# A change to a kernel

A Trainium2 kernel in raw Bass. Each change is traced through the code before it is run; then its result is given, and at the end why.

## The inputs

From the reference program:

~~~python
kernel_name = 'mk_vit_tower_d1_tok_img256_r4_ca8fe8'
~~~

The reference program's inputs, by name, type and shape:

~~~text
x: float32 [16, 1, 224, 224]
L0_tok_W: float32 [64, 64]
L0_tok_b: float32 [64]
L0_attn_Wk: float32 [64, 64]
L0_attn_Wq: float32 [64, 64]
L0_attn_Wv: float32 [64, 64]
L0_attn_Wlr: float32 [64, 1]
L0_attn_blr: float32 [1]
L0_attn_Ws: float32 [2, 64, 64]
L0_attn_bs: float32 [2, 64]
L0_ffn_ln1_w: float32 [64]
L0_ffn_ln2_w: float32 [64]
L0_ffn_wq: float32 [64, 64]
L0_ffn_wk: float32 [32, 64]
L0_ffn_wv: float32 [32, 64]
L0_ffn_wo: float32 [64, 64]
L0_ffn_router_w: float32 [8, 64]
L0_ffn_w1: float32 [8, 170, 64]
L0_ffn_w2: float32 [8, 64, 170]
L0_ffn_w3: float32 [8, 170, 64]
~~~

## The kernel

This version passes the check below. Parts that the changes do not touch are left out, as marked.

~~~python
from contextlib import ExitStack
import numpy as np
import concourse.bass as bass
from concourse import mybir
F32 = mybir.dt.float32
F32R = mybir.dt.float32r
BF16 = mybir.dt.bfloat16
ALU = mybir.AluOpType
ACT = mybir.ActivationFunctionType
AX = mybir.AxisListType
IMAGES = 16
SIDE = 28
TOK = SIDE * SIDE
TP = 112
NT = TOK // TP
D = 64
PATCH = 8
NH, NKV, HD = 4, 2, 16
QK = (NH + NKV) * HD
# ... lines 20 to 30 left out
Q_ROWS = 96
# ... lines 32 to 37 left out
C_FOLD = C_DEN + 128
C_LOW64 = C_FOLD + 64
C_LOW32 = C_LOW64 + 1
C_MAXROW = C_LOW32 + 1
C_RANK = C_MAXROW + NH
C_HALF = C_RANK + NT * NE
C_ALL = C_HALF + NT
def shape_constants():
# ... lines 46 to 48 left out
    for out in range(3):
        for r in range(128):
            part, d = (r % 64) // 16, r % 16
            src = (out * 2 + r // 64) * HD + d
# ... lines 53 to 59 left out
    for r in range(128):
        c[32 * (r // 32) + HD, C_DEN + r // 32] = 1
    c[:, C_FOLD:C_FOLD + 64] = np.concatenate([np.eye(64), np.eye(64)])
    c[64:, C_LOW64] = -1
    c[32:64, C_LOW32] = -1
    for h in range(NH):
# ... lines 66 to 68 left out
    inv = 1.0 / 10000.0 ** (np.arange(0, HD, 2, dtype=np.float32) / HD)
    freqs = np.outer(np.arange(TOK, dtype=np.float32), inv)
    emb = np.concatenate([freqs, freqs], -1)
    sign = np.where(np.arange(HD) < HD // 2, -1, 1).astype(np.float32)
    cos = np.tile(np.cos(emb).T, (NH + NKV, 1))
    sin = np.tile((np.sin(emb) * sign).T, (NH + NKV, 1))
# ... lines 75 to 81 left out
class Steps:
    def __init__(self, eng, sem):
        self.eng, self.sem, self.start, self.n, self.base = eng, sem, 0, 0, 0
    def round(self, i, per):
        self.n, self.base = 0, self.start + i * per
    def link(self, ins):
        self.n += 1
        ins.then_inc(self.sem, 1)
        self.eng.wait_ge(self.sem, self.base + self.n)
def vit_block(nc, A):
    ctx = ExitStack()
    with ctx:
# ... lines 94 to 98 left out
        rope = sb("rope", [QK, 2, TOK])
        sel = sb("sel", [128, 6, 128], F32R)
# ... lines 101 to 112 left out
        NA = 2 * QK + NKV * HD
# ... lines 114 to 124 left out
        wo = sb("wo", [128, D])
        hx_store = nc.dram_tensor("hx_store", (TP, IMAGES, 2 * NT * D), F32, kind="Internal").ap()
        gacc = sb("gacc", [D + 1, 2, D])
        gtmp = sb("gtmp", [D + 1, 2, D])
        pv = sb("pv", [128, TOK])
        patch = pv[0:D + 1, :]
# ... lines 131 to 144 left out
        h2_held, x2_held = sb("h2_held", [TP, NT, D]), sb("x2_held", [TP, NT, D])
        rest = sb("rest", [TP, NT, D])
        sq2 = sb("sq2", [TP, NT, D])
        st2 = sb("st2", [TP, 8, NT])
        xd2 = sb("xd2", [TP, NT, 2, D])
        xd = sb("xd", [TP, NT, 2, D])
        xh = sb("xh", [128, TOK], F32R)
        xs = sb("xs", [128, TOK], F32R)
        xm = sb("xm", [128, TOK], F32R)
        xmh = sb("xmh", [128, TOK], F32R)
        qk = sb("qk", [QK, TOK])
        qkh = sb("qkh", [QK, TOK], F32R)
        qkl = sb("qkl", [QK, TOK], F32R)
        qx = sb("qx", [Q_ROWS, NH, TOK], F32R)
        kx = sb("kx", [Q_ROWS, NKV, TOK], F32R)
        v1 = sb("v1", [TP, NT, NKV, 32])
        mx = sb("mx", [TP, NT, 32])
        pt = sb("pt", [128, 2, NH, TOK])
        mraw = pt[:].rearrange("p a h n -> p (a h n)")[:, 0:2 * PAIRS * PAIR_W]
        rden = sb("rden", [TP, NT, NH])
        ke2 = sb("ke2", [TP, NT, D + 2])
        yn = sb("yn", [128, TOK])
        qk_sin = yn[0:QK, :]
        rt = sb("rt", [TP, 8, NT, NE])
        wt = sb("wt", [TP, NT, 40])
        wth = xmh[0:40, :]
# ... lines 171 to 181 left out
        for s in range(2):
            hid = [hh[0:TP, k // 3, k % 3, :].rearrange("p (t f) -> p t f", f=D) for k in range(6)]
            IM.append(Image(
                patch=(patch, yn[0:D + 1, :])[s], hx_row=(hx_row, hx_b)[s],
                h=(h_in, hx_b[:, 0:NT * D].rearrange("p (t f) -> p t f", f=D))[s],
                x1=(x1, hx_b[:, NT * D:].rearrange("p (t f) -> p t f", f=D))[s],
                xt=(xt[:], cols(xd))[s], at=(at[:], cols(xd2))[s],
# ... lines 189 to 191 left out
                dz=(dz[:], rows(su, 1))[s], dz1=(dz1[:], rows(bw, 0))[s], st=(st, st2)[s], bank=4 * s))
        P = ctx.enter_context(nc.psum_tensor("P", [128, 8, BANK], F32))
        flat = P[:, :, :].rearrange("p b n -> p (b n)")
        def tiles(b):
            return P[0:TP, b, 0:NT * D].rearrange("p (t f) -> p t f", f=D)
        def tok_cols(c):
            t0, t1 = CHUNKS[c]
            return slice(t0 * TP, t1 * TP)
# ... lines 200 to 208 stand in the diff
                next(stages[which], None)
# ... lines 210 to 244 stand in the diff
            sig1 keys_saved alr_ready si1_ready slope1_ready a1_ready values_read z2_ps sig2 si2_ready
            slope2_ready dz2_ready da_ps dz1_ready grad_ps dve_steps grads_summed pool_steps""".split()
        S1 = [{n: sem(f"{n}_{s}") for n in in_first} for s in range(2)]
        def first_pass(eng, image):
# ... lines 249 to 255 stand in the diff
                             (wk_t[:], A["wk_t"]), (wq_t[:], A["wq_t"]), (w1l_t[:], A["w1l_t"]), (ws[:], A["ws"]),
                             (wproj[:, 64:193], A["wproj"]), (wqproj[:, D:], A["wqp"]),
                             (araw[0:64, :], A["attnw"]), (araw[64:128, :], A["attnw"]),
# ... lines 259 to 261 left out
                             (w2[:], A["w2"]), (wo[:], A["wo"])):
                sp.dma_start(dst, src).then_inc(S["loaded"], 16)
            with sp.Fori(0, IMAGES // 2) as r:
# ... lines 265 to 272 left out
            for s in range(2):
                sp.wait_ge(S1[s]["hx_stored"], 16 * (IMAGES // 2) + 16)
# ... lines 275 to 279 left out
            def result_out(i):
                sp.wait_ge(S["out_ready"], i + 2)
# ... lines 282 to 284 left out
            with sp.Fori(0, IMAGES - 3) as i:
                result_out(i)
                hx_in(i + 3)
            for i in range(IMAGES - 3, IMAGES):
                result_out(i)
            sp.wait_ge(S["out_sent"], 16 * IMAGES + 16)
        N_LOADS = 19
        @block.gpsimd
        def _(pool):
            setting = Steps(pool, S["pool_set"])
            settings = [(v1[:], 0.0), (mx[:], 0.0), (wt[:], 0.0), (gacc[:], 0.0),
                        (kx[64:96, :, :].bitcast(F32), 1.0), (wproj[:, 193:194], 0.0),
                        (v1[:, :, :, HD:HD + 1], 1.0)]
# ... lines 298 to 305 left out
            def image(r, s):
# ... lines 307 to 310 left out
                for layer, (given, out, done) in enumerate((("si1_ready", m.sp1, "slope1_ready"),
# ... lines 312 to 314 left out
                    nc.gpsimd.tensor_tensor(out, m.si, m.sg, ALU.mult).then_inc(S["pool_steps"], 1)
                    nc.gpsimd.tensor_tensor(m.sq, m.si, m.sg, ALU.add).then_inc(S["pool_steps"], 1)
# ... lines 317 to 324 left out
            def memory(i):
# ... lines 326 to 330 left out
            def prepare(i):
                pool.wait_ge(S["xd_ps"], 2 * i + 1)
                pool.sem_inc(S["waited"], 1)
                nc.gpsimd.memset(qx[64:96, :, :].bitcast(F32), 0.0).then_inc(S["qx_zero"], 1)
                pool.wait_ge(S["qx_zero"], i + 1)
                yield
            def maxima(i):
                yield
            def scores(i):
                for n, (kb, q0, q1) in enumerate(PIECES):
                    if q0 == kb * TP:
                        for hp in range(2):
                            pool.wait_ge(S["exp_done"], i * 22 + 2 * n + hp + 1)
                            pool.sem_inc(S["waited"], 1)
                            d = pt[0:TP, kb % 2, 2 * hp:2 * hp + 2, kb * TP:(kb + 1) * TP]
                            nc.gpsimd.affine_select(out=d, in_=d, compare_op=ALU.is_ge, fill=0.0, base=0,
                                                    pattern=[[0, 2], [1, TP]], channel_multiplier=-1
# ... lines 348 to 361 stand in the diff
                        if p == 0:
                            pool.sem_inc(S["waited"], 1)
                            ins = nc.gpsimd.tensor_copy(zacc[:, cols], zz[:, g % 2, 0:w])
                        else:
                            ins = nc.gpsimd.tensor_tensor(zacc[:, cols], zacc[:, cols], zz[:, g % 2, 0:w], ALU.add)
                        ins.then_inc(S["z_added"], 1)
                        pool.wait_ge(S["z_added"], 8 * j + g + 1)
                    yield
            second_pass(pool, memory, prepare, maxima, scores, after, experts)
        @block.tensor
        def _(pe):
            mm = nc.tensor.matmul
            def transposes(src, rows, b, ready):
                pe.sem_inc(S["waited"], 1)
                for c, (t0, t1) in enumerate(CHUNKS):
                    for t in range(t0, t1):
                        last = nc.tensor.transpose(P[0:rows, b + c, (t - t0) * TP:(t - t0 + 1) * TP],
                                                   src(t), ident[0:TP, 0:TP])
                    last.then_inc(ready, 1)
            pe.wait_ge(S["loaded"], 16 * N_LOADS)
            pe.wait_ge(S["set_done"], 1)
            mm(P[0:D, 0, 0:D], wk_t[:], ws[0:D, 0, :], start=True, stop=True).then_inc(S["wz0_ps"], 1)
            pe.wait_ge(S["wproj_ready"], 1)
            def tiled(b, lhs, rhs, ready):
                for t in range(NT):
                    last = mm(P[0:TP, b, t * D:(t + 1) * D], lhs(t), rhs, start=True, stop=True)
                last.then_inc(ready, 1)
            def image(r, s):
# ... lines 390 to 394 left out
                tiled(b, lambda t: m.patch[:, tile(t)], tokw[:], S["h_ps"])
# ... lines 396 to 400 left out
                for t in range(NT):
                    o = b * BANK + t * 256
                    last = mm(flat[0:TP, o:o + 194], m.xt[:, tile(t)], wproj[:], start=True, stop=True)
# ... lines 404 to 409 left out
                tiled(b + 2, lambda t: m.at[:, tile(t)], ws[:, 1, :], S["z2_ps"])
# ... lines 411 to 413 left out
                for t in range(NT):
                    mm(P[0:D + 1, b + 3, 256 + D:256 + 2 * D], m.a1[:, t, 0:D + 1], m.dz[:, t, :],
# ... lines 416 to 418 left out
                tiled(b + 2, lambda t: m.xt[0:D, tile(t)], w1l_t[:], S["da_ps"])
# ... lines 420 to 422 left out
                for t in range(NT):
                    last = mm(P[0:D + 1, b + 3, 256:256 + D], m.ke[:, t, 0:D + 1], m.dz1[:, t, :],
# ... lines 425 to 429 left out
            mm(P[0:D, 0, 0:D], wq_t[:], nws[0:D, 0, :], start=True, stop=True).then_inc(S["wz_ps"], 1)
# ... lines 431 to 433 left out
            def turned(src):
                return lambda t: src[:, t, :, :].rearrange("p a f -> p (a f)")
            def memory(i):
# ... lines 437 to 440 left out
                for t in range(NT):
                    last = mm(flat[0:TP, 4 * BANK + t * 128:4 * BANK + t * 128 + 128], xt[:, t * TP:(t + 1) * TP],
# ... lines 443 to 449 left out
                tiled(4, lambda t: at[:, t * TP:(t + 1) * TP], nws[:, 1, :], S["pre_ps"])
                yield
                pe.wait_ge(S["z2_used"], i + 1)
# ... lines 453 to 492 stand in the diff
                        o = (n % 2) * BANK if qt < 4 else 0
                        if n >= 2:
                            pe.wait_ge(S["smax_read"], 28 * i + n - (1 if qt < 4 else 0))
                        keys = (qt + 1) * TP
                        for k0 in range(0, keys, BANK):
                            k1 = min(keys, k0 + BANK)
                            diag = max(k0, qt * TP)
                            mm(flat[0:TP, o + k0:o + k1], qx[:, h, qt * TP:keys], kx[:, h // 2, k0:k1],
                               start=True, stop=diag >= k1)
                            if diag < k1:
# ... lines 503 to 509 stand in the diff
                    for t in range(t0, t1):
                        last = mm(P[64:96, c, (t - t0) * TP:(t - t0 + 1) * TP], mx[:, t, :], ident[0:TP, 0:TP],
                                  start=True, stop=True)
# ... lines 513 to 515 left out
                def weights(n):
                    kb, q0, q1 = PIECES[n]
                    for hp in range(2):
# ... lines 519 to 521 left out
                        for j in range(2):
                            last = mm(P[0:TP, (m % 2) * 2 + j, 0:q1 - q0], kx[:, hp, kb * TP:(kb + 1) * TP],
                                      qx[:, 2 * hp + j, q0:q1], start=True, stop=True)
                        last.then_inc(S["st_ps"], 1)
                def values(n):
# ... lines 527 to 530 left out
                    c = q0 >= 448
                    for h in range(NH):
                        last = mm(P[32 * h:32 * h + 32, 6 + c, q0 - 448 * c:q1 - 448 * c], v1[:, kb, h // 2, :],
# ... lines 534 to 540 stand in the diff
                        weights(n)
                    values(n - 1)
                    yield
# ... lines 544 to 564 stand in the diff
                    c, p, k = n // 12, n // 3 % 4, n % 3
                    m = TAIL_W if k == 2 else MAIN
                    for b, ready, freed in ((2, "h1_ps", "silu_done"), (4, "h3_ps", "hh_ready")):
# ... lines 568 to 570 left out
                        for w in (wmh, wml):
                            last = mm(P[0:m, b + n % 2, 0:width(c)], w[:, o:o + m], xm[:, tok_cols(c)],
                                      start=(w is wmh), stop=(w is wml))
                        last.then_inc(S[ready], 1)
                def down(g):
                    c, p = g // 4, g % 4
                    w = width(c)
                    if g >= 1:
                        pe.wait_ge(S["bw_saved"], 8 * j + g)
                    mm(P[:, 7, 0:w], selp[:, p, :], wts[:, tok_cols(c)], start=True,
# ... lines 581 to 584 left out
                    for e in range(2):
                        mm(P[64 * e:64 * e + 64, 6, 0:w], w2[:, 3 * p + e, :], hh[:, g % 2, e, 0:w], start=True,
                           stop=False)
                    for e in range(2):
# ... lines 589 to 608 stand in the diff
                pe.wait_ge(S["z_added"], 8 * j + 8)
                for t in range(NT):
                    last = mm(P[0:TP, 6, t * D:(t + 1) * D], zacc[:, t * TP:(t + 1) * TP],
# ... lines 612 to 614 left out
            second_pass(pe, memory, prepare, maxima, scores, after, experts)
        @block.scalar
        def _(act):
            copy = lambda out, in_: nc.scalar.activation(out, in_, ACT.Copy)
            def evacuate(dst, rows, b, ps, ready, i, per, n):
                for c in range(2):
                    act.wait_ge(S[ps], i * per + n + c)
                    copy(dst[0:rows, tok_cols(c)], P[0:rows, b + c, 0:width(c)]).then_inc(S[ready], 1)
            act.wait_ge(S["set_done"], 1)
            def image(r, s):
                m, S = IM[s], S1[s]
                b = m.bank
                def evacuate(dst, n):
                    for c in range(2):
                        act.wait_ge(S["xt_ps"], 6 * r + n + c)
                        copy(dst[0:D, tok_cols(c)], P[0:D, b + c, 0:width(c)]).then_inc(S["xt_ready"], 1)
                act.wait_ge(S["h_ps"], r + 1)
                act.wait_ge(S["hx_stored"], 16 * r + 16)
                copy(m.h, tiles(b)).then_inc(S["h_saved"], 1)
                yield
                evacuate(m.xt, 1)
# ... lines 636 to 642 left out
                evacuate(m.at, 3)
# ... lines 644 to 646 left out
                nc.scalar.activation(m.sg, tiles(b + 2), ACT.Sigmoid).then_inc(S["sig2"], 1)
                yield
                evacuate(m.xt, 5)
                yield
            first_pass(act, image)
            def memory(i):
                evacuate(xt, D, 4, "pre_ps", "ar_ready", i, 6, 1)
# ... lines 654 to 656 left out
                nc.scalar.activation(sg[:], zq[:, :, 0:D], ACT.Tanh, scale=0.5).then_inc(S["tanh_z"], 1)
                yield
                evacuate(at, D, 4, "pre_ps", "ar_ready", i, 6, 4)
                yield
                act.wait_ge(S["pre_ps"], 6 * i + 6)
                nc.scalar.activation(sg[:], tiles(4), ACT.Tanh, scale=0.5).then_inc(S["tanh_z2"], 1)
                yield
# ... lines 664 to 682 stand in the diff
                act.wait_ge(S["mxt_ps"], 2 * i + 1)
                for h in range(NH):
                    nc.scalar.activation(qx[64:96, h, tok_cols(0)], P[64:96, 0, 0:width(0)], ACT.Copy,
                                         scale=con[64:96, C_MAXROW + h:C_MAXROW + h + 1]
                                         ).then_inc(S["mrow_act"], 1)
                for n, (kb, q0, q1) in enumerate(PIECES):
                    if kb >= 2:
                        act.wait_ge(S["pv_ps"], 11 * i + first_piece(kb - 1))
                    for hp in range(2):
                        m = 2 * n + hp
                        act.wait_ge(S["st_ps"], 22 * i + m + 1)
                        b = (m % 2) * 2
                        nc.scalar.activation(pt[0:TP, kb % 2, 2 * hp:2 * hp + 2, q0:q1],
# ... lines 696 to 714 stand in the diff
                        act.wait_ge(S["h1_ps"], 24 * j + n + 1)
                        if n >= 2:
# ... lines 717 to 725 stand in the diff
                        if g >= 2:
                            act.wait_ge(S["z_ready"], 8 * j + g - 1)
                        copy(bw[:, g % 2, 0:w], P[:, 7, 0:w]).then_inc(S["bw_saved"], 1)
                    yield
            second_pass(act, memory, prepare, maxima, scores, after, experts)
        @block.vector
        def _(dve):
# ... lines 733 to 737 left out
            def mean_rstd(src, centre, var, rstd, n, link, st=st, sq=sq[:], xc=xc[:]):
                if centre:
                    link(V.reduce_sum(st[:, 0, :], src, axis=AX.X))
                    link(V.tensor_scalar(st[:, 1, :], st[:, 0, :], 1.0 / D, None, ALU.mult))
                    link(V.tensor_tensor(xc, src, over_tiles(st[:, 1, :]), ALU.subtract))
                    src = xc
                link(V.tensor_tensor(sq, src, src, ALU.mult))
                link(V.reduce_sum(st[:, 5, :], sq, axis=AX.X))
                V.tensor_scalar(st[:, 2, :], st[:, 5, :], 1.0 / D, EPS_LN if centre else EPS_RMS, ALU.mult,
                                ALU.add).then_inc(var, 1)
# ... lines 748 to 750 left out
            V.tensor_copy(sel[:], con[:, C_SELH:C_SELH + 768].rearrange("p (o r) -> p o r", o=6))
# ... lines 752 to 754 left out
            for raw, hi, lo, ln in ((araw, wah, wal, 0), (rraw, wrh, wrl, 1), (mraw, wmh, wml, 1)):
                link(V.tensor_scalar(raw[:], raw[:], lnw[:, ln:ln + 1], None, ALU.mult))
# ... lines 757 to 766 left out
            dve.sem_inc(S["out_sent"], 16)
            dve.sem_inc(S["out_ready"], 1)
            chains = [Steps(dve, S1[s]["dve_steps"]) for s in range(2)]
            def image(r, s):
                m, S = IM[s], S1[s]
                chains[s].round(r, D1)
# ... lines 773 to 776 left out
                V.tensor_tensor(m.x1, m.xc, over_tiles(m.st[:, 3, :]), ALU.mult).then_inc(S["x1_ready"], 1)
# ... lines 778 to 781 left out
                V.tensor_tensor(m.si, pr[:, :, 0:D], m.sg, ALU.mult).then_inc(S["si1_ready"], 1)
                dve.wait_ge(S["si1_ready"], r + 1)
                V.tensor_tensor(m.a1[:, :, 0:D], m.ke[:, :, 0:D], m.si, ALU.add).then_inc(S["a1_ready"], 1)
# ... lines 785 to 787 left out
                link(V.tensor_scalar(m.st[:, 6, :], m.st[:, 4, :], MAX_ALR * 2.0 / D, None, ALU.mult))
# ... lines 789 to 791 left out
                V.tensor_tensor(m.si, tiles(b + 2), m.sg, ALU.mult).then_inc(S["si2_ready"], 1)
                dve.wait_ge(S["si2_ready"], r + 1)
                link(V.tensor_tensor(m.xc, m.xc, m.si, ALU.add))
                link(V.tensor_tensor(m.dp, m.xc, over_tiles(m.st[:, 6, :]), ALU.mult))
                dve.wait_ge(S["slope2_ready"], r + 1)
                V.tensor_tensor(m.dz, m.dp, m.sp2, ALU.mult).then_inc(S["dz2_ready"], 1)
# ... lines 798 to 800 left out
                link(V.tensor_tensor(m.xc, tiles(b + 2), m.dp, ALU.add))
                V.tensor_tensor(m.dz1, m.xc, m.sp1, ALU.mult).then_inc(S["dz1_ready"], 1)
                yield
                dve.wait_ge(S["grad_ps"], r + 1)
                V.tensor_tensor(gacc[:], gacc[:], P[0:D + 1, b + 3, 256:256 + 2 * D].rearrange(
                    "p (l n) -> p l n", l=2), ALU.add).then_inc(S["grads_summed"], 1)
                dve.wait_ge(S["grads_summed"], r + 2)
                assert chains[s].n == D1, chains[s].n
                yield
            first_pass(dve, image)
            link(V.tensor_scalar(gtmp[:], gacc[:], -1.0, None, ALU.mult))
            link(V.tensor_tensor(gtmp[:], gacc[:], gtmp[:], ALU.max))
            link(V.tensor_scalar(gtmp[:], gtmp[:], EPS_ADAM, None, ALU.add))
            link(V.reciprocal(gtmp[:], gtmp[:]))
            link(V.tensor_tensor(gtmp[:], gacc[:], gtmp[:], ALU.mult))
            link(V.tensor_scalar(gtmp[:], gtmp[:], LR, None, ALU.mult))
            link(V.tensor_scalar(nws[:], ws[:], 1.0 - LR * WD, None, ALU.mult))
# ... lines 818 to 823 left out
            def normed(src, i, link, stats, squares, var, rstd, count, dup, ready):
                mean_rstd(src, False, S[var], S[rstd], count, link, stats, squares)
                V.tensor_tensor(dup[:], src.unsqueeze(2).broadcast_to([TP, NT, 2, D]),
                                stats[:, 3, :].unsqueeze(2).unsqueeze(3).broadcast_to([TP, NT, 2, D]),
                                ALU.mult).then_inc(S[ready], 1)
            def low_parts(dst, high, low, b, given, ready, i):
                r = dst.shape[0]
                for c in range(2):
                    dve.wait_ge(S[given], 2 * i + c + 1)
                    V.scalar_tensor_tensor(dst[:, tok_cols(c)], high[:, tok_cols(c)].bitcast(F32),
                                           con[0:r, low:low + 1], P[0:r, b + c, 0:width(c)], ALU.mult,
                                           ALU.add).then_inc(S[ready], 1)
            pre = Steps(dve, S["pre_steps"])
            post = Steps(dve, S["post_steps"])
            route = Steps(dve, S["route_steps"])
            def memory(i):
                pre.round(i, D_MEMORY)
                yield
                zq = flat[0:TP, 4 * BANK:4 * BANK + NT * 128].rearrange("p (t f) -> p t f", f=128)
                dve.wait_ge(S["tanh_z"], i + 1)
                pre.link(V.scalar_tensor_tensor(sq[:], sg[:], 1.0, zq[:, :, 0:D], ALU.add, ALU.mult))
                V.scalar_tensor_tensor(a1[:, :, 0:D], sq[:], 0.5, zq[:, :, D:], ALU.mult,
                                       ALU.add).then_inc(S["a1_used"], 1)
                dve.wait_ge(S["a1_used"], i + 1)
                pre.link(V.tensor_tensor(h2[:], a1[:, :, 0:D], h_in, ALU.add))
# ... lines 849 to 851 left out
                dve.wait_ge(S["tanh_z2"], i + 1)
                V.scalar_tensor_tensor(sq[:], sg[:], 1.0, tiles(4), ALU.add, ALU.mult).then_inc(S["z2_used"], 1)
                dve.wait_ge(S["z2_used"], i + 1)
                pre.link(V.scalar_tensor_tensor(h2[:], sq[:], 0.5, h2[:], ALU.mult, ALU.add))
                yield
                mean_rstd(h2[:], True, S["var_pre"], S["rstd_pre"], 2 * i + 1, pre.link)
                pre.link(V.tensor_tensor(x2[:], xc[:], over_tiles(st[:, 3, :]), ALU.mult))
                normed(x2[:], i, pre.link, st, sq[:], "var_pre", "rstd_pre", 2 * i + 2, xd, "xd_ready")
                assert pre.n == D_MEMORY, pre.n
                yield
            def prepare(i):
                low_parts(xs, xh, C_LOW64, 0, "xh_ready", "xs_ready", i)
# ... lines 864 to 883 stand in the diff
                        n = qt * NH + h
                        dve.wait_ge(S["smax_ps"], 28 * i + n + 1)
# ... lines 886 to 892 stand in the diff
                dve.wait_ge(S["held"], i + 1)
                dve.wait_ge(S["mxt_ps"], 2 * i + 2)
                for h in range(NH):
                    V.tensor_scalar(qx[64:96, h, tok_cols(1)], P[64:96, 1, 0:width(1)],
                                    con[64:96, C_MAXROW + h:C_MAXROW + h + 1], None,
                                    ALU.mult).then_inc(S["mrow_dve"], 1)
                yield
            rank = con[0:TP, C_RANK:C_RANK + NT * NE].rearrange("p (t e) -> p t e", e=NE)
            def after(i):
# ... lines 902 to 924 stand in the diff
                dve.wait_ge(S["logit_ps"], i + 1)
                lg = P[0:TP, 7, 0:NT * NE].rearrange("p (t e) -> p t e", e=NE)
                link(V.reduce_max(st2[:, 0, :], lg, axis=AX.X))
                V.tensor_tensor(rs(0), lg, over_tiles(st2[:, 0, :], NE), ALU.subtract).then_inc(S["logit_read"], 1)
                yield
                dve.wait_ge(S["exp_r"], i + 1)
# ... lines 931 to 936 stand in the diff
                    link(V.tensor_tensor(rs(3), src, over_tiles(st2[:, 4 + k, :], NE), ALU.is_equal))
                    link(V.tensor_tensor(rs(3), rs(3), rank, ALU.mult))
                    link(V.reduce_max(st2[:, 6, :], rs(3), axis=AX.X))
                    link(V.tensor_tensor(rs(4 + k), rank, over_tiles(st2[:, 6, :], NE), ALU.is_equal))
                    if k == 0:
                        link(V.scalar_tensor_tensor(rs(2), rs(4), -2.0, rs(1), ALU.mult, ALU.add))
                        src = rs(2)
                    yield
                link(V.tensor_tensor(rs(5), rs(5), rs(4), ALU.add))
                link(V.tensor_tensor(rs(1), rs(1), rs(5), ALU.mult))
                link(V.reduce_sum(st2[:, 6, :], rs(1), axis=AX.X))
                link(V.tensor_scalar(st2[:, 6, :], st2[:, 6, :], EPS_TOP, None, ALU.add))
                link(V.reciprocal(st2[:, 6, :], st2[:, 6, :]))
                link(V.tensor_tensor(wt[:, :, 0:NE], rs(1), over_tiles(st2[:, 6, :], NE), ALU.mult))
                V.tensor_copy(wt[:, :, 32:40], wt[:, :, 0:NE]).then_inc(S["wt_ready"], 1)
                yield
                low_parts(wts, wth, C_LOW32, 6, "wth_ready", "wts_ready", i)
# ... lines 954 to 962 stand in the diff
                        g = n // 3
                        dve.wait_ge(S["silu_done"], 24 * j + n + 1)
                        dve.wait_ge(S["h3_ps"], 24 * j + n + 1)
                        if g >= 2:
                            dve.wait_ge(S["y_ps"], 8 * j + g - 1)
# ... lines 968 to 975 stand in the diff
                        if g >= 2:
                            dve.wait_ge(S["z_added"], 8 * j + g - 1)
                        V.tensor_tensor(zz[:, g % 2, 0:w], bw[:, g % 2, 0:w], P[:, 6, 0:w],
                                        ALU.mult).then_inc(S["z_ready"], 1)
                    yield
                dve.wait_ge(S["fold_ps"], j + 1)
# ... lines 982 to 988 stand in the diff
    return next(n for n, p in enumerate(PIECES) if p[0] == kb)
def lay_out(x, L0_tok_W, L0_tok_b, L0_attn_Wk, L0_attn_Wq, L0_attn_Wv, L0_attn_Wlr, L0_attn_blr, L0_attn_Ws,
            L0_attn_bs, L0_ffn_ln1_w, L0_ffn_ln2_w, L0_ffn_wq, L0_ffn_wk, L0_ffn_wv, L0_ffn_wo, L0_ffn_router_w,
            L0_ffn_w1, L0_ffn_w2, L0_ffn_w3):
    n = SIDE
    patches = x.reshape(IMAGES, n, PATCH, n, PATCH).transpose(2, 4, 0, 1, 3).reshape(D, IMAGES * TOK)
# ... lines 995 to 999 left out
    half = HD // 2
    swap = (np.arange(QK) // HD) * HD + (np.arange(QK) % HD + half) % HD
# ... lines 1002 to 1015 left out
    wo = zero(128, D)
    for h in range(NH):
        wo[32 * h:32 * h + HD] = L0_ffn_wo[:, h * HD:(h + 1) * HD].T
    con, rope = shape_constants()
    out = {
        "con": con, "rope": rope, "patches": patches,
# ... lines 1022 to 1026 left out
        "w13": w13, "w2": w2, "wo": wo,
    }
    return {k: np.ascontiguousarray(v) for k, v in out.items()}
def kernel(**inputs):
# ... lines 1031 to 1035 left out
    out = nc.dram_tensor("out_tokens", (IMAGES * TOK, D), F32, kind="ExternalOutput").ap()
# ... lines 1037 to 1039 left out
    return r.results[0]["out_tokens"].reshape(IMAGES, TOK, D)
~~~

## The check

Each version is built for the chip and then run in the instruction-level simulator with its race detector on. The run must end, and the outputs must be finite and agree with the reference within bounds. A version can fail by a data race, a semaphore race, a deadlock, NaN or inf, wrong values, a read of memory that it has not written, or a refusal by the build. The simulator fills memory that was never written with NaN and refuses most reads of bytes that still belong to an earlier tile.

## Change 1, to the kernel above

~~~diff
--- before.py
+++ after.py
@@ -200,9 +200,11 @@
         def width(c):
             return (CHUNKS[c][1] - CHUNKS[c][0]) * TP
         def spread_rows(copy, o, c):
-            dst, first, b = kx if o == 2 else qx, 0 if o == 2 else 2 * o, (2 * o + c) % 4
+            dst, first, b = kx if o == 2 else qx, 0 if o == 2 else 2 * o, c
             copy(dst[0:64, first, tok_cols(c)], P[0:64, b, 0:width(c)])
             return copy(dst[0:64, first + 1, tok_cols(c)], P[64:128, b, 0:width(c)])
+        def is_image(i, which):
+            return isinstance(i, int) and i == which
         def in_turn(*stages):
             order, stages = stages[0], list(stages[1:])
             for which in order:
@@ -210,35 +212,34 @@
             for stage in stages:
                 for _ in stage:
                     pass
-        def second_pass(eng, memory, prepare, maxima, scores, after, experts):
-            experts_and_maxima = [0, 1] * 28
-            scores_and_memory = [0, 0, 1] * 6
-            after_and_prepare = [0, 1] * 4
+        def second_pass(eng, memory, prepare, maxima, scores, after, experts, sum_up=lambda i: None):
+            scores_and_memory = [0, 1, 0, 1, 0, 0, 1, 0, 0, 1, 0, 1]
+            experts_and_rest = [0, 1, 0, 1, 0, 2, 0, 1, 0, 2, 0, 1, 2, 0, 2, 0, 1, 2, 0, 2, 0, 2] + [0, 3] * 20
             def round_(i, first=False, last=False):
                 if first:
                     in_turn([], memory(i))
                     in_turn([], prepare(i))
                     in_turn([], maxima(i))
-                else:
-                    in_turn(experts_and_maxima, experts(i - 1), maxima(i))
+                before = iter(()) if first else experts(i - 1)
                 if last:
                     in_turn([], scores(i))
-                    in_turn([], after(i))
-                    in_turn([], experts(i))
+                    in_turn(experts_and_rest, before, after(i), iter(()), iter(()))
                 else:
                     in_turn(scores_and_memory, scores(i), memory(i + 1))
-                    in_turn(after_and_prepare, after(i), prepare(i + 1))
+                    in_turn(experts_and_rest, before, after(i), prepare(i + 1), maxima(i + 1))
+                sum_up(i)
             round_(0, first=True)
             with eng.Fori(1, IMAGES - 1) as i:
                 round_(i)
             round_(IMAGES - 1, last=True)
+            in_turn([], experts(IMAGES - 1))
         names = """loaded set_done weights_split wz0_ps wproj_ready dve_steps
             nws_ready wz_ps wqproj_ready hx_back hx_free pre_ps ar_ready a1_used
             xd_ready xd_ps xh_ready xs_ready qk_ps v_saved rope_done qkh_ready qkl_ready spread_ps qx_zero
             smax_ps smax_read mxt_ps mrow_act mrow_dve st_ps exp_done diag_done pv_ps pv_saved den_ps
             yn_ready rden_ready rdent_ps wo_ps logit_ps logit_read exp_r wt_ready wt_ps wth_ready wts_ready bw_ps
             bw_saved h1_ps h3_ps hh_ready y_ps z_ready z_added fold_ps out_ready out_sent
-            pool_set waited tanh_z tanh_z2 rope_read rows_act rows_dve held post_steps pre_steps route_steps z2_used rest_ready
+            pool_set waited tanh_z tanh_z2 rope_read rows_act rows_dve held post_steps pre_steps route_steps z2_used wo_used rest_ready
             rstd_post rstd_pre silu_done var_post var_pre xd2_ps xd2_ready xm_ready xmh_ready""".split()
         S = {n: sem(n) for n in names}
         in_first = """patch_in patch_used h_ps h_saved var_ready rstd_ready x1_ready hx_stored xt_ps xt_ready proj_ps
@@ -249,7 +250,7 @@
             with eng.Fori(0, IMAGES // 2) as r:
                 in_turn([0, 1] * 9, image(r, 0), image(r, 1))
         block = ctx.enter_context(nc.Block())
-        D1, D_MEMORY, D_AFTER, D_ROUTER = 9, 11, 4, 21
+        D1, D_MEMORY, D_AFTER, D_ROUTER = 9, 11, 3, 21
         @block.sync
         def _(sp):
             for dst, src in ((con[:], A["con"]), (rope[:], A["rope"]), (tokw[:], A["tokw"]),
@@ -348,14 +349,16 @@
                                                     ).then_inc(S["diag_done"], 1)
                     yield
             def after(i):
-                yield
-                yield
+                for k in range(3):
+                    yield
                 rstd(st2, "var_post", "rstd_post", i + 1)
                 yield
             def experts(j):
-                for n in range(27):
-                    if n % 3 == 2 and n > 2:
-                        g = n // 3 - 1
+                yield
+                yield
+                for n in range(28):
+                    if n % 3 == 0 and n > 3:
+                        g = n // 3 - 2
                         c, p = g // PAIRS, g % PAIRS
                         w, cols = width(c), tok_cols(c)
                         pool.wait_ge(S["z_ready"], 8 * j + g + 1)
@@ -453,40 +456,43 @@
                 yield
             def prepare(i):
                 pe.wait_ge(S["xd_ready"], i + 1)
+                if not is_image(i, 0):
+                    pe.wait_ge(S["yn_ready"], 2 * i)
                 transposes(turned(xd), 128, 0, S["xd_ps"])
                 yield
                 pe.wait_ge(S["xs_ready"], 2 * i + 2)
+                if not is_image(i, 0):
+                    pe.wait_ge(S["wo_used"], i)
                 for c in range(2):
+                    if c == 1:
+                        pe.wait_ge(S["rope_read"], 2 * i + 1)
                     for k in range(2):
                         for w in (wah, wal):
-                            last = mm(P[0:QK, 2 - 2 * c + k, 0:width(c)], w[:, k * QK:(k + 1) * QK],
+                            last = mm(P[0:QK, k, 0:width(c)], w[:, k * QK:(k + 1) * QK],
                                       xs[:, tok_cols(c)], start=(w is wah), stop=(w is wal))
                     last.then_inc(S["qk_ps"], 1)
-                pe.wait_ge(S["rope_read"], 2 * i + 1)
+                    yield
+                pe.wait_ge(S["rope_read"], 2 * i + 2)
                 for t in range(NT):
                     for w in (wah, wal):
-                        last = mm(P[0:TP, 2, t * 32:(t + 1) * 32], xs[:, t * TP:(t + 1) * TP], w[:, 2 * QK:],
+                        last = mm(P[0:TP, 0, t * 32:(t + 1) * 32], xs[:, t * TP:(t + 1) * TP], w[:, 2 * QK:],
                                   start=(w is wah), stop=(w is wal))
                 last.then_inc(S["qk_ps"], 1)
                 yield
-                yield
                 pe.wait_ge(S["qkl_ready"], i + 1)
+                pe.wait_ge(S["v_saved"], i + 1)
                 for o in range(3):
                     for c in range(2):
-                        n = 2 * o + c
-                        if o == 2:
-                            pe.wait_ge(S["rows_act" if c == 0 else "rows_dve"], 3 * i + 1)
-                        if n == 2:
-                            pe.wait_ge(S["v_saved"], i + 1)
-                        b = n % 4
-                        mm(P[:, b, 0:width(c)], sel[0:QK, o, :], qkh[:, tok_cols(c)], start=True, stop=False)
-                        mm(P[:, b, 0:width(c)], sel[0:QK, 3 + o, :], qkl[:, tok_cols(c)], start=False,
+                        if o:
+                            pe.wait_ge(S["rows_act" if c == 0 else "rows_dve"], 3 * i + o)
+                        mm(P[:, c, 0:width(c)], sel[0:QK, o, :], qkh[:, tok_cols(c)], start=True, stop=False)
+                        mm(P[:, c, 0:width(c)], sel[0:QK, 3 + o, :], qkl[:, tok_cols(c)], start=False,
                            stop=True).then_inc(S["spread_ps"], 1)
+                    yield
+            def maxima(i):
+                pe.wait_ge(S["qx_zero"], i + 1)
                 pe.wait_ge(S["rows_act"], 3 * i + 3)
                 pe.wait_ge(S["rows_dve"], 3 * i + 3)
-                yield
-            def maxima(i):
-                pe.wait_ge(S["qx_zero"], i + 1)
                 for qt in range(NT):
                     for h in range(NH):
                         n = qt * NH + h
@@ -503,7 +509,8 @@
                                 last = mm(flat[0:TP, o + diag:o + k1], idb[:],
                                           maskb[:, diag - qt * TP:k1 - qt * TP], start=False, stop=True)
                         last.then_inc(S["smax_ps"], 1)
-                        yield
+                        if qt >= 4 or h % 2:
+                            yield
             def scores(i):
                 pe.wait_ge(S["smax_read"], 28 * i + 28)
                 for c, (t0, t1) in enumerate(CHUNKS):
@@ -534,7 +541,8 @@
                                   pt[0:TP, kb % 2, h, q0:q1], start=(kb == 0), stop=(kb == (6 if c else 3)))
                     last.then_inc(S["pv_ps"], 1)
                 weights(0)
-                pe.wait_ge(S["out_ready"], i + 1)
+                if not is_image(i, 0):
+                    pe.wait_ge(S["out_ready"], i)
                 yield
                 for n in range(1, len(PIECES) + 1):
                     if n < len(PIECES):
@@ -544,21 +552,17 @@
             def after(i):
                 pe.wait_ge(S["pv_saved"], 2 * i + 2)
                 for t in range(NT):
-                    last = mm(P[0:TP, 4, t * NH:(t + 1) * NH], pv[:, t * TP:(t + 1) * TP],
+                    last = mm(P[0:TP, 0, t * NH:(t + 1) * NH], pv[:, t * TP:(t + 1) * TP],
                               con[:, C_DEN:C_DEN + NH], start=True, stop=True)
                 last.then_inc(S["den_ps"], 1)
+                yield
                 pe.wait_ge(S["rden_ready"], i + 1)
-                transposes(turned(xd2), 128, 4, S["rdent_ps"])
+                transposes(turned(xd2), 128, 0, S["rdent_ps"])
                 yield
                 pe.wait_ge(S["yn_ready"], 2 * i + 2)
-                for t in range(NT):
-                    last = mm(P[0:TP, 6, t * D:(t + 1) * D], yn[:, t * TP:(t + 1) * TP], wo[:], start=True,
-                              stop=True)
-                last.then_inc(S["wo_ps"], 1)
-                yield
-                yield
-                pe.wait_ge(S["xd2_ready"], i + 1)
-                transposes(turned(xd2), 128, 4, S["xd2_ps"])
+                if not is_image(i, IMAGES - 1):
+                    pe.wait_ge(S["xs_ready"], 2 * i + 4)
+                tiled(0, lambda t: yn[:, t * TP:(t + 1) * TP], wo[:], S["wo_ps"])
                 yield
             def experts(j):
                 def up(n):
@@ -589,20 +593,24 @@
                         last = mm(P[64 * e:64 * e + 64, 6, 0:w], w2[64 * e:64 * e + TAIL, 3 * p + 2, :],
                                   hh[64 * e:64 * e + TAIL, g % 2, 2, 0:w], start=False, stop=True)
                     last.then_inc(S["y_ps"], 1)
+                pe.wait_ge(S["xd2_ready"], j + 1)
+                transposes(turned(xd2), 128, 4, S["xd2_ps"])
+                yield
                 pe.wait_ge(S["xm_ready"], 2 * j + 2)
                 for t in range(NT):
                     for w in (wrh, wrl):
                         last = mm(P[0:TP, 7, t * NE:(t + 1) * NE], xm[:, t * TP:(t + 1) * TP], w[:],
                                   start=(w is wrh), stop=(w is wrl))
                 last.then_inc(S["logit_ps"], 1)
-                for n in range(26):
+                yield
+                for n in range(27):
                     if n < 24:
                         up(n)
-                    if n == 3:
+                    if n == 4:
                         pe.wait_ge(S["wt_ready"], j + 1)
                         transposes(lambda t: wt[:, t, :], 40, 6, S["wt_ps"])
-                    if n % 3 == 1 and n > 1:
-                        if n == 4:
+                    if n % 3 == 2 and n > 2:
+                        if n == 5:
                             pe.wait_ge(S["wts_ready"], 2 * j + 2)
                         down(n // 3 - 1)
                     yield
@@ -664,19 +672,20 @@
             def prepare(i):
                 evacuate(xh, 128, 0, "xd_ps", "xh_ready", i, 2, 1)
                 yield
+                yield
+                yield
                 act.wait_ge(S["qk_ps"], 3 * i + 3)
-                v = P[0:TP, 2, 0:NT * 32].rearrange("p (t g d) -> p t g d", g=NKV, d=HD)
+                v = P[0:TP, 0, 0:NT * 32].rearrange("p (t g d) -> p t g d", g=NKV, d=HD)
                 for g in range(NKV):
                     last = copy(v1[:, :, g, 0:HD], v[:, :, g, :])
                 last.then_inc(S["v_saved"], 1)
-                yield
                 act.wait_ge(S["rope_done"], i + 1)
                 copy(qkh[:], qk[:]).then_inc(S["qkh_ready"], 1)
                 yield
                 for o in range(3):
                     act.wait_ge(S["spread_ps"], 6 * i + 2 * o + 1)
                     spread_rows(copy, o, 0).then_inc(S["rows_act"], 1)
-                yield
+                    yield
             def maxima(i):
                 yield
             def scores(i):
@@ -696,19 +705,18 @@
                                              P[0:TP, b:b + 2, 0:q1 - q0], ACT.Exp,
                                              scale=float(HD) ** -0.5).then_inc(S["exp_done"], 1)
                     yield
-            def after(i):
                 act.wait_ge(S["pv_ps"], 11 * i + 11)
                 for c in range(2):
                     copy(pv[:, tok_cols(c)], P[:, 6 + c, 0:width(c)]).then_inc(S["pv_saved"], 1)
-                yield
-                yield
-                yield
-                evacuate(xmh, 128, 4, "xd2_ps", "xmh_ready", i, 2, 1)
+            def after(i):
                 yield
             def experts(j):
+                evacuate(xmh, 128, 4, "xd2_ps", "xmh_ready", j, 2, 1)
+                yield
                 act.wait_ge(S["logit_read"], j + 1)
                 nc.scalar.activation(rt[:, 1, :, :], rt[:, 0, :, :], ACT.Exp).then_inc(S["exp_r"], 1)
-                for n in range(26):
+                yield
+                for n in range(27):
                     if n < 24:
                         w = width(n // 12)
                         r = TAIL_W if n % 3 == 2 else MAIN
@@ -717,9 +725,9 @@
                             act.wait_ge(S["hh_ready"], 24 * j + n - 1)
                         nc.scalar.activation(su[0:r, n % 2, 0:w], P[0:r, 2 + n % 2, 0:w],
                                              ACT.Silu).then_inc(S["silu_done"], 1)
-                    if n == 3:
+                    if n == 4:
                         evacuate(wth, 40, 6, "wt_ps", "wth_ready", j, 2, 1)
-                    if n % 3 == 1 and n > 1:
+                    if n % 3 == 2 and n > 2:
                         g = n // 3 - 1
                         w = width(g // 4)
                         act.wait_ge(S["bw_ps"], 8 * j + g + 1)
@@ -864,20 +872,19 @@
                 yield
                 for c in range(2):
                     dve.wait_ge(S["qk_ps"], 3 * i + c + 1)
-                    b = 2 - 2 * c
-                    V.tensor_tensor(qk[:, tok_cols(c)], P[0:QK, b, 0:width(c)], rope[:, 0, tok_cols(c)], ALU.mult)
-                    V.tensor_tensor(qk_sin[:, tok_cols(c)], P[0:QK, b + 1, 0:width(c)], rope[:, 1, tok_cols(c)],
+                    V.tensor_tensor(qk[:, tok_cols(c)], P[0:QK, 0, 0:width(c)], rope[:, 0, tok_cols(c)], ALU.mult)
+                    V.tensor_tensor(qk_sin[:, tok_cols(c)], P[0:QK, 1, 0:width(c)], rope[:, 1, tok_cols(c)],
                                     ALU.mult).then_inc(S["rope_read"], 1)
+                    yield
                 dve.wait_ge(S["rope_read"], 2 * i + 2)
                 V.tensor_tensor(qk[:], qk[:], qk_sin[:], ALU.add).then_inc(S["rope_done"], 1)
-                yield
                 dve.wait_ge(S["qkh_ready"], i + 1)
                 V.tensor_tensor(qkl[:], qk[:], qkh[:].bitcast(F32), ALU.subtract).then_inc(S["qkl_ready"], 1)
                 yield
                 for o in range(3):
                     dve.wait_ge(S["spread_ps"], 6 * i + 2 * o + 2)
                     spread_rows(V.tensor_copy, o, 1).then_inc(S["rows_dve"], 1)
-                yield
+                    yield
             def maxima(i):
                 for qt in range(NT):
                     for h in range(NH):
@@ -886,7 +893,8 @@
                         o = (n % 2) * BANK if qt < 4 else 0
                         V.reduce_max(mx[:, qt, h:h + 1], flat[0:TP, o:o + (qt + 1) * TP],
                                      axis=AX.X).then_inc(S["smax_read"], 1)
-                        yield
+                        if qt >= 4 or h % 2:
+                            yield
             def scores(i):
                 V.tensor_copy(h2_held[:], h2[:])
                 V.tensor_copy(x2_held[:], x2[:]).then_inc(S["held"], 1)
@@ -902,23 +910,25 @@
                 post.round(i, D_AFTER)
                 link = post.link
                 dve.wait_ge(S["den_ps"], i + 1)
-                link(V.reciprocal(rden[:], P[0:TP, 4, 0:NT * NH].rearrange("p (t h) -> p t h", h=NH)))
+                link(V.reciprocal(rden[:], P[0:TP, 0, 0:NT * NH].rearrange("p (t h) -> p t h", h=NH)))
                 V.tensor_copy(xd2[:].rearrange("p t a (b n) -> p t (a b) n", n=32),
                               rden[:].unsqueeze(3).broadcast_to([TP, NT, NH, 32])).then_inc(S["rden_ready"], 1)
+                yield
                 for c in range(2):
                     dve.wait_ge(S["rdent_ps"], 2 * i + c + 1)
-                    V.tensor_tensor(yn[:, tok_cols(c)], pv[:, tok_cols(c)], P[:, 4 + c, 0:width(c)],
+                    V.tensor_tensor(yn[:, tok_cols(c)], pv[:, tok_cols(c)], P[:, c, 0:width(c)],
                                     ALU.mult).then_inc(S["yn_ready"], 1)
                 yield
                 dve.wait_ge(S["wo_ps"], i + 1)
-                link(V.tensor_tensor(x2_held[:], x2_held[:], tiles(6), ALU.add))
+                V.tensor_tensor(x2_held[:], x2_held[:], tiles(0), ALU.add).then_inc(S["wo_used"], 1)
+                dve.wait_ge(S["wo_used"], i + 1)
+                yield
+                normed(x2_held[:], i, link, st2, sq2[:], "var_post", "rstd_post", i + 1, xd2, "xd2_ready")
+                assert post.n == D_AFTER, post.n
+                yield
+            def sum_up(i):
                 V.tensor_tensor(rest[:], h2_held[:], x2_held[:], ALU.add).then_inc(S["rest_ready"], 1)
-                yield
-                normed(x2_held[:], i, link, st2, sq2[:], "var_post", "rstd_post", i + 1, xd2, "xd2_ready")
-                yield
-                low_parts(xm, xmh, C_LOW64, 4, "xmh_ready", "xm_ready", i)
-                yield
-                assert post.n == D_AFTER, post.n
+                dve.wait_ge(S["rest_ready"], i + 1)
             def router(i):
                 route.round(i, D_ROUTER)
                 link = route.link
@@ -931,6 +941,7 @@
                 link(V.reduce_sum(st2[:, 1, :], rs(1), axis=AX.X))
                 link(V.reciprocal(st2[:, 1, :], st2[:, 1, :]))
                 link(V.tensor_tensor(rs(1), rs(1), over_tiles(st2[:, 1, :], NE), ALU.mult))
+                yield
                 src = rs(1)
                 for k in range(2):
                     link(V.reduce_max(st2[:, 4 + k, :], src, axis=AX.X))
@@ -954,9 +965,12 @@
                 assert route.n == D_ROUTER, route.n
                 yield
             def experts(j):
+                low_parts(xm, xmh, C_LOW64, 4, "xmh_ready", "xm_ready", j)
+                yield
                 routing = router(j)
                 next(routing)
-                for n in range(27):
+                yield
+                for n in range(28):
                     if n < 24:
                         w = width(n // 12)
                         r = TAIL_W if n % 3 == 2 else MAIN
@@ -968,8 +982,8 @@
                         V.tensor_tensor(hh[0:r, g % 2, n % 3, 0:w], su[0:r, n % 2, 0:w],
                                         P[0:r, 4 + n % 2, 0:w], ALU.mult).then_inc(S["hh_ready"], 1)
                     next(routing, None)
-                    if n % 3 == 2 and n > 2:
-                        g = n // 3 - 1
+                    if n % 3 == 0 and n > 3:
+                        g = n // 3 - 2
                         w = width(g // 4)
                         dve.wait_ge(S["y_ps"], 8 * j + g + 1)
                         dve.wait_ge(S["bw_saved"], 8 * j + g + 1)
@@ -982,7 +996,7 @@
                 dve.wait_ge(S["out_sent"], j * 16 + 16)
                 V.tensor_tensor(res[:], rest[:], tiles(6), ALU.add).then_inc(S["out_ready"], 1)
                 yield
-            second_pass(dve, memory, prepare, maxima, scores, after, experts)
+            second_pass(dve, memory, prepare, maxima, scores, after, experts, sum_up)
 PIECES = [(kb, q0, q1) for kb in range(NT)
           for q0, q1 in (((kb * TP, 448), (448, TOK)) if kb < 4 else ((kb * TP, TOK),))]
 def first_piece(kb):
~~~

### Trace

1. Hunks in order.
- `spread_rows`: bank becomes `c`. `is_image` is new.
- `second_pass`: new orders. `experts(i-1)`, `after(i)`, `prepare(i+1)` and `maxima(i+1)` now share one interleave, then `sum_up(i)`.
- Semaphore `wo_used` added; `D_AFTER` 4 to 3.
- Pool: later yields in `after`, z work delayed by one n.
- PE: prepare uses banks 0 and 1 only; waits on `yn_ready`, `wo_used`, `rope_read` added. Maxima yields change, the `out_ready` threshold is i. `after` uses banks 0/1; the `xd2` transposes move into experts.
- ACT: `pv` save moves to scores, `xmh` evacuation to experts.
- DVE: matching bank and yield changes; `rest` moves to `sum_up`, `xm` low parts to experts.

2. Order positions. Stage 0 (experts) is at 0,2,4,6,8,10,13,15,18,20, then 20 more. Stage 1 (after) is at 1,3,7,11,16. Stage 2 (prepare) is at 5,9,12,14,17,19,21. Maxima yields: qt 0..3 give 2 each and qt 4..6 give 4 each, 20 in all, matching `[0, 3] * 20`. Experts gets 30 slots. Empty iterators are safe through `next(..., None)`.

3. Do banks 0/1 survive the after/prepare interleave? On PE: den (pos 1), rdent transposes (3), xd transposes (5), wo (7), qk c=0 (9), qk c=1 (12), v (14), spreads (17,19,21). Den waits `pv_saved` 2i+2, which ACT gives after every Exp read. Rdent waits `rden_ready`, after the reciprocal's link. For image i+1, the xd transposes wait `yn_ready` 2(i+1), so both yn reads are done. Wo waits `xs_ready` 2i+4, which covers ACT's xh reads too, since `low_parts` waits for them. Qk c=0 waits `wo_used` i+1. Qk c=1 waits `rope_read` 2(i+1)+1, and v waits the next count. The first spread waits `v_saved`; later ones wait `rows_act`/`rows_dve` 3i+o. Each reuse closes.

4. Do the other engines reach those waits in the same order? DVE: rden at 1, yn at 3, xs at 5, `wo_used` at 7, rope c=0 at 9, normed at 11, rope c=1 at 12, rope_done and qkl at 14. ACT has three yields, then v copy and qkh at 14. At 14 the cycle candidate is DVE waiting `qkh_ready` while ACT waits `qk_ps` 3i+3 and `rope_done`; DVE issues `rope_done` first and PE issues v after `rope_read`. No cycle. Pool's fourth after slot holds `rstd`, at position 11 beside DVE's normed.

5. `qk_sin = yn[0:QK]`: can prepare(i+1) overwrite yn under the wo matmul? The DVE write waits `qk_ps` 3(i+1)+1, issued by PE after wo. MATMULs complete in program order (the Trainium skill, TensorE page), so wo has read yn. Closed.

6. `xd2` now carries normed data into the next round. Does rden overwrite it early? PE transposes it at position 0, before den at position 1; DVE writes only after `den_ps` i+1. The normed write at 11 follows `wo_ps`, itself after the rdent transposes. Next round's E0 waits `xd2_ready` j+1. Closed.

7. `st2` is shared by `router(i-1)` and `normed` of after(i). Normed writes rows 5 and 2 and reads 3. Router rows are 0, 1, 4, 5, 6; the k=1 row 5 is written and consumed by `is_equal` without a yield between, and rows 0, 1, 4, 6 are likewise consumed inside one segment. Normed is also one segment. Pool's `rstd` body is left out, but DVE waits for it inside that segment before any router operation resumes.

8. Experts counts. E0 is xd2/xmh/xm, E1 logits/exp/first routing, E2 is n=0. Routing advances: n=0 softmax, n=1 k=0, n=2 k=1, n=3 `wt_ready`, n=4 wts low parts. PE transposes wt at n=4 and waits `wts_ready` at n=5. ACT evacuates wth at n=4. `down(0)` comes at n=5, z(0) at n=6; `down(g)` at 3g+5 follows z(g-1) at 3g+3. The DVE n=6 hh needs `y_ps` 8j+1, given at n=5. The last ones are `down(7)` at n=26 and z(7) at n=27 (E29). PE's fold in E29 waits `z_added` 8j+8, supplied by DVE and Pool in their E29; DVE needs `down(7)` from E28 and earlier maxima. DVE's `fold_ps` wait follows in the drain.

9. Expert banks. Up uses 2..5, y 6, wt 6 and 7, bw/logit 7. Logits in bank 7 come at position 2, after PE's `pv_saved` wait. E0 writes banks 4/5 after memory(i+1), whose PE side waits `z2_used`. Prepare, after and maxima stay in 0/1: maxima spans at most 784 columns from bank 0, or 448 from bank 1. Scores(i) values write banks 6/7 after `out_ready` i, which is 1 + (i-1) results, so experts(i-2) has been read. For i=0 the skip is harmless, since no experts ran. Weights(0) in banks 2/3 follow the earlier fold, whose chain covers silu and hh reads.

10. Maxima waits: for qt<4, n=2k+1 needs `smax_read` 28i+2k, finished in chunk k-1. For qt>=4 one score per chunk needs n, also finished. The moved `rows_act`/`rows_dve` waits stand ahead of the first matmul and cover bank and operand readiness.

11. Scores/memory interleave: DVE's scores is first in the order, so both held copies precede memory(i+1)'s h2 write. Chunks of each stage keep their relative order on all engines. Some PE memory lines are left out; no printed scores chunk waits on a memory chunk. ACT's `pv` save after piece 10 needs `pv_ps` 11i+11, from PE's last scores chunk, which needs no later ACT work.

12. `rest`: experts(i-1) reads it into `res` before `sum_up(i)` overwrites it, both on DVE, whose queue is strict FIFO; experts(i) then reads the new value after `rest_ready`. This write now directly follows its last reader; elementwise streaming reads ahead of the next instruction's writes, and the hazard the Trainium skill's VectorE page warns of is read-after-write, which the wait covers. `x2_held` is waited through `wo_used`.

13. `D_AFTER`: reciprocal 1, normed square and sum 2, total 3, so the assert holds. `D_ROUTER` gains only a yield. The last image: `is_image(15, 15)` skips the absent `xs_ready` 34. The Fori index is no int, so it keeps all waits. PSUM operands go only to PE, ACT and DVE.

14. Definitions of `wts`, `zacc`, `zz` and `su` are left out; an alias with `xs` or `qk` cannot be judged. Weighing: no printed fault. The riskiest new access is the `qk_sin` write over `yn`, closed by wo preceding the qk matmuls and the `qk_ps` wait. The forecast is a pass.

Verdict before the run: it passes the check (chance of passing: 85 in 100).

### Result

The version failed with a data race.

~~~text
RaceCondition: Single-core race (core 0)
WRITE(rest) without proper synchronization with prior op READ(rest) which is DVE instruction #578, but this WRITE is only synchronized with DVE instructions through #576.
Prior Instruction I-4546 : DVE TensorTensor wait:S[out_sent]>=R[DVE_tmp_4543] out=[dt.float32@dz_set:[[448, 112], [1, 448]]] in=[dt.float32@rest_set:[[448, 112], [1, 448]], dt.float32@P_set+3072:[[4096, 112], [1, 448]]] op=AluOpType.add  update:S[out_ready]++1
Current Instruction I-4547 : DVE TensorTensor out=[dt.float32@rest_set:[[448, 112], [1, 448]]] in=[dt.float32@h2_held_set:[[448, 112], [1, 448]], dt.float32@x2_held_set:[[448, 112], [1, 448]]] op=AluOpType.add  update:S[rest_ready]++1
~~~

## Why change 1 failed

Another version passed the same check. Against the failing version:

~~~diff
--- before.py
+++ after.py
@@ -927,6 +927,7 @@
                 assert post.n == D_AFTER, post.n
                 yield
             def sum_up(i):
+                dve.wait_ge(S["out_ready"], i + 1)
                 V.tensor_tensor(rest[:], h2_held[:], x2_held[:], ALU.add).then_inc(S["rest_ready"], 1)
                 dve.wait_ge(S["rest_ready"], i + 1)
             def router(i):
~~~

In `experts(j)` the Vector engine issues `V.tensor_tensor(res[:], rest[:], tiles(6), ALU.add).then_inc(S["out_ready"], 1)`. `round_` then calls `sum_up(i)` with i = j + 1, whose first instruction writes `rest`. No Vector wait lies between them, and the wait on `rest_ready` comes after the write. The message states this: the read is DVE #578, while the write is ordered only through #576. The rule, taken from the message, is that queue order on the Vector engine does not count as completion of the earlier read.

The first kernel wrote `rest` in `after(i)`. PE's `scores(i)` had waited for `S["out_ready"]` at i + 1, and Vector's `after(i)` waited for `den_ps`, issued later by PE, so the read was complete. The change lowers PE's wait to i and moves the write.

The repair waits for `out_ready` at i + 1. The count starts at 1 and images 0 to i − 1 add i, so the wait covers exactly that read and truly orders the pair. For i = 0 the initial 1 meets it.

Whether a chip would be harmed is unclear (not run). The VectorE page measures unwaited read-after-write on one engine; it does not settle this write-after-read.

The trace in hindsight. Step 12 is wrong. It found the exact pair, "This write now directly follows its last reader", and closed it with "both on DVE, whose queue is strict FIFO" and "elementwise streaming reads ahead of the next instruction's writes". The first is issue order; the second is stated by no page. The cited read-after-write warning does not license the reverse case.

The printed code showed the gap. The only wait in `sum_up` followed the write, and the wait before the `res` addition was on `out_sent`, which cannot cover that addition's own read. Step 9 had computed that PE's `out_ready` threshold i covers only `experts(i-2)`, yet step 12 did not ask what had ordered the `rest` write before, when the threshold was i + 1. The added `dve.wait_ge(S["wo_used"], i + 1)` and the `Steps.link` waits also show that the kernel waits on its own engine. The other recounted positions and thresholds stand; the passing version shows no second fault in the simulator.

To carry over. When a write moves next to its buffer's last reader on the same Vector queue, or a wait threshold elsewhere is lowered, find the wait that covers that reader's completion before the write. Strict FIFO issue on the Vector queue alone does not satisfy this race detector.
